# A change to a kernel

A Trainium2 kernel in raw Bass. Each change is traced through the code before it is run; then its result is given, and at the end why.

## The inputs

From the reference program:

~~~python
kernel_name = 'mk_seq_postln_d2_jaxref_r8_2ad373'
~~~

The reference program's inputs, by name, type and shape:

~~~text
L0_attn_x: float32 [1, 1024, 256]
L0_attn_Wq: float32 [16, 256, 16]
L0_attn_bq: float32 [16, 16]
L0_attn_Wk: float32 [16, 256, 16]
L0_attn_bk: float32 [16, 16]
L0_attn_Wv: float32 [16, 256, 16]
L0_attn_bv: float32 [16, 16]
L0_attn_Wo: float32 [256, 256]
L0_attn_bo: float32 [256]
L0_ffn_w_router: float32 [8, 256]
L0_ffn_wg: float32 [8, 128, 256]
L0_ffn_wu: float32 [8, 128, 256]
L0_ffn_wd: float32 [8, 256, 128]
L0_ffn_sw_gate: float32 [512, 256]
L0_ffn_sw_up: float32 [512, 256]
L0_ffn_sw_down: float32 [256, 512]
L0_ffn_gate_w: float32 [1, 256]
L1_attn_wq: float32 [256, 256]
L1_attn_wk: float32 [256, 256]
L1_attn_wv: float32 [256, 256]
L1_attn_wo: float32 [256, 256]
L1_ffn_Wg: float32 [256, 4]
L1_ffn_bg: float32 [4]
L1_ffn_W1: float32 [4, 256, 1024]
L1_ffn_W2: float32 [4, 1024, 256]
~~~

## The kernel

This version passes the check below. Parts that the changes do not touch are left out, as marked.

~~~python
from contextlib import ExitStack
import numpy as np
import concourse.bass as bass
from concourse import mybir
F32 = mybir.dt.float32
F32R = mybir.dt.float32r
BF16 = mybir.dt.bfloat16
ALU = mybir.AluOpType
ACT = mybir.ActivationFunctionType
AX = mybir.AxisListType
P = 128
T = 1024
D = 256
H = 16
HD = D // H
NT = T // P
KD = D // P
HALF = 512
# ... lines 19 to 27 left out
CAP = T // E1
MT1 = H1 // P
C_ID, C_CM, C_CMT, C_T8, C_T4, C_IOTA, C_SLOT, C_TRI, C_END = 0, 128, 256, 384, 448, 464, 720, 722, 850
ROWS = 3 * HD
SIDE = P // 2
# ... lines 33 to 39 stand in the diff
        self.nc, self.numbers = nc, []
    def __call__(self, name):
        sem = self.enter_context(self.nc.semaphore(name))
        self.numbers.append(sem.num)
        return sem
    def clear(self):
# ... lines 46 to 48 left out
        with self.nc.Block() as block:
            @block.sync
            def _(sp):
                for start, end in zip(starts, ends):
                    sp.sem_clear(range(start, end))
def product(pe, out, lhs, rhs, first, last):
    (lh, ll), (rh, rl) = lhs, rhs
    pe.matmul(out, lh, rl, start=first, stop=False, skip_group_check=True)
    pe.matmul(out, ll, rh, start=False, stop=False, skip_group_check=True)
    return pe.matmul(out, lh, rh, start=False, stop=last, skip_group_check=True)
def load_and_split(nc, mem, dram):
    with ExitStack() as ctx:
        sem = lambda name: mem["semaphore"](name)
# ... lines 62 to 65 left out
        x_high, w_high, low_done, preset = sem("x_high"), sem("w_high"), sem("low_done"), sem("preset")
        block = ctx.enter_context(nc.Block())
        @block.sync
        def _(sp):
            for k in range(KD):
                sp.dma_start(x_raw[:, k, :], dram["x_t"][:, k, :]).then_inc(x_in[k], 16)
            for n in range(2):
                sp.dma_start(w_raw[:, 2 * n:2 * n + 2, :], dram["w_attn"][:, 2 * n:2 * n + 2, :]).then_inc(w_in[n], 16)
            sp.dma_start(mem["consts"][:, :], dram["consts"]).then_inc(consts_in, 16)
            sp.dma_start(mem["bias_qk"][:, :], dram["bias_qk"]).then_inc(rest_in, 16)
            sp.dma_start(mem["bias_v"][:, :], dram["bias_v"].broadcast_to([P, D])).then_inc(rest_in, 16)
            sp.dma_start(mem["bias_o"][:, :], dram["bias_o"].broadcast_to([P, D])).then_inc(rest_in, 16)
            sp.dma_start(mem["bias_g"][:, :], dram["bias_g"].broadcast_to([P, E1])).then_inc(rest_in, 16)
            sp.wait_ge(rest_in, 16 * 4)
        @block.scalar
        def _(act):
            for k in range(KD):
                act.wait_ge(x_in[k], 16)
                act.activation(mem["xt_h"][:, k, :], x_raw[:, k, :], ACT.Copy).then_inc(x_high, 1)
            for n in range(2):
                w = slice(2 * n, 2 * n + 2)
                act.wait_ge(w_in[n], 16)
                act.activation(mem["wa_h"][:, w, :], w_raw[:, w, :], ACT.Copy).then_inc(w_high, 1)
        @block.gpsimd
        def _(pool):
            for side in range(2):
                rows = slice(side * SIDE + 32, (side + 1) * SIDE)
                pool.memset(mem["k_stack"][rows, :, :].bitcast(F32), 1.0).then_inc(preset, 1)
                pool.memset(mem["q_stack"][rows, :, :].bitcast(F32), 0.0).then_inc(preset, 1)
# ... lines 95 to 100 stand in the diff
                dve.wait_ge(x_high, k + 1)
                dve.tensor_tensor(mem["xt_l"][:, k, :], x_raw[:, k, :], mem["xt_h"][:, k, :].bitcast(F32),
                                  ALU.subtract).then_inc(low_done, 1)
            for n in range(2):
                w = slice(2 * n, 2 * n + 2)
# ... lines 106 to 112 stand in the diff
    causal, rope = layer == 0, layer == 1
# ... lines 114 to 120 stand in the diff
    def first_query(kt):
        return kt * P if causal else 0
    def query_tile(s):
        return NT - 1 - s % NT
    def keys_end(qt):
        return (qt + 1) * P if causal else T
# ... lines 127 to 130 left out
    with ExitStack() as ctx:
        sem = lambda name: mem["semaphore"](f"{name}_{layer}")
        sb = lambda name, shape, dt=F32: ctx.enter_context(nc.sbuf_tensor(f"{name}_{layer}", shape, dt))
        probs = sb("probs", [P, 4, T])
        part_rows = sb("part_rows", [P, 4, T], F32R)
# ... lines 136 to 146 stand in the diff
        written = [sem(f"written{m}") for m in range(2 * KD)]
        loaded = [sem(f"loaded{j}") for j in range(4)]
        max_loaded = [sem(f"max_loaded{j}") for j in range(4)]
# ... lines 150 to 158 stand in the diff
        def stack(name, h, rows):
            side, slot = h % 4 // 2, h % 2
# ... lines 161 to 166 stand in the diff
                t, m, _ = units[2 * g]
                rows, high, low = slice(m * P, (m + 1) * P), parts[:, g % 2, 0, :].bitcast(F32), parts[:, g % 2, 1, :].bitcast(F32)
                sp.wait_ge(low_ready, 2 * g + 2)
                sp.dma_start(scratch[t][rows, 0, :], high).then_inc(written[g], 16)
                sp.dma_start(scratch[t][rows, 1, :], high if t == "q" else low).then_inc(written[g], 16)
                sp.dma_start(scratch[t][rows, 2, :], low if t == "q" else high).then_inc(written[g], 16)
            def load_stacks(h):
                for name, t in (("q_stack", "q"), ("k_stack", "k")):
                    src = scratch[t][h * HD:(h + 1) * HD, :, :].rearrange("d l t -> (d l) t")
                    sp.dma_start(stack(name, h, slice(0, ROWS)).bitcast(F32), src).then_inc(loaded[h % 4], 16)
            def load_max(h):
                sp.wait_ge(max_ready, h + 1)
                for i in range(4):
                    dst = stack("q_stack", h, slice(TOP, SIDE)).bitcast(F32).rearrange("l (t i c) -> l t i c", i=4, c=32)[:, :, i, :]
                    sp.dma_start(dst, max_rows[32 * i:32 * i + 2 * NT, h % 2, :]).then_inc(max_loaded[h % 4], 16)
            if rope:
                sp.dma_start(tables, dram["rope"]).then_inc(extra_in, 16)
            else:
                sp.dma_start(mem["x"][:, :, :], dram["x_tok"]).then_inc(extra_in, 16)
            write_parts(0)
            write_parts(1)
            sp.wait_ge(written[0], 48)
            sp.wait_ge(written[1], 48)
            for h in range(4):
                load_stacks(h)
            write_parts(2)
            write_parts(3)
            load_max(0)
# ... lines 195 to 231 stand in the diff
                h, qt = s // NT, query_tile(s)
                parts_of = pieces(0, keys_end(qt))
                if n >= len(parts_of):
                    return
                a, b = parts_of[n]
                if n == 0:
                    if s % NT == 0:
                        pe.wait_ge(loaded[h % 4], 32 * (h // 4 + 1))
                    if s >= 2:
                        pe.wait_ge(scores_free, s - 1)
                mm = pe.matmul(scores_bank(s, a, b), stack("q_stack", h, slice(0, TOP))[:, qt * P:(qt + 1) * P],
                               stack("k_stack", h, slice(0, TOP))[:, a:b], start=True, stop=True)
                if n == len(parts_of) - 1:
                    mm.then_inc(scores_ready, 1)
            def transposed_scores(t, n):
                h, kt, at = t // NT, t % NT, st_number(t) + n
# ... lines 248 to 254 left out
                pe.matmul(bank(at % 3, 0, b - a), stack("k_stack", h, slice(0, SIDE))[:, kt * P:(kt + 1) * P],
                          stack("q_stack", h, slice(0, SIDE))[:, a:b], start=True, stop=True).then_inc(st_ready, 1)
            def times_v(t):
                h, kt = t // NT, t % NT
                first = kt if causal else 0
                if kt == 0 and h:
                    pe.wait_ge(sums_out, h)
                pe.wait_ge(exp_done, st_number(t + 1))
                if causal:
                    pe.wait_ge(masked, t + 1)
                for c in range(QUADS):
                    out = bank(7, h % 2 * (T // QUADS) + first * STRIP, (NT - first) * STRIP)
                    cols = probs[:, t % 4, :].rearrange("p (i c x) -> p c i x", c=QUADS, x=STRIP)[:, c, first:, :]
                    mm = pe.matmul(out[c * 2 * HD:(c + 1) * 2 * HD, :], v_ones[:, h, kt, :], cols,
# ... lines 269 to 289 stand in the diff
                    if t + 2 * NT < H * NT:
                        scores(t + 2 * NT, n)
# ... lines 292 to 299 stand in the diff
                g = u // 2
                act.wait_ge(unit_out, u + 1)
                if g >= 2 and n == 0:
# ... lines 303 to 313 stand in the diff
                    act.wait_ge(st_ready, at + 1)
                    act.activation(probs[:, t % 4, a:b], bank(at % 3, 0, b - a), ACT.Exp).then_inc(exp_done, 1)
# ... lines 316 to 322 stand in the diff
            act.wait_ge(written[3], 48)
            for t in range(H * NT):
# ... lines 325 to 331 stand in the diff
                g, n = u // 2, u % 2
                high, low = [parts[:, g % 2, l, n * HALF:(n + 1) * HALF] for l in range(2)]
                pool.wait_ge(high_ready, u + 1)
                pool.tensor_tensor(low, flat[:, u % 2, :], high.bitcast(F32), ALU.subtract).then_inc(low_ready, 1)
# ... lines 336 to 368 stand in the diff
                t, m, n = units[u]
# ... lines 370 to 376 stand in the diff
                    dve.tensor_scalar(dst, src, bias, scale, ALU.add, ALU.mult).then_inc(unit_out, 1)
                else:
                    cols = slice(n * HALF, (n + 1) * HALF)
                    if u == 0:
# ... lines 381 to 387 stand in the diff
                    dve.tensor_tensor(dst, dst, turned[:, u % 2, :], ALU.add).then_inc(unit_out, 1)
# ... lines 389 to 395 stand in the diff
                end = keys_end(qt)
                dve.wait_ge(scores_ready, s + 1)
                if causal:
                    dve.tensor_tensor_reduce(masked_scores[:, s % 2, 0:end], scores_bank(s, 0, end), mem["wide_mask"][:, T - end:T], 1.0, MASKED,
                                             ALU.add, ALU.max, row_max[:, h % 2, qt:qt + 1]).then_inc(scores_free, 1)
                else:
                    dve.tensor_reduce(row_max[:, h % 2, qt:qt + 1], scores_bank(s, 0, end), AX.X, ALU.max).then_inc(scores_free, 1)
            def finish_max(h):
                high, low = mem["max_parts"][:, 0:NT], mem["max_parts"][:, NT:2 * NT]
                dve.wait_ge(scores_free, (h + 1) * NT)
                dve.tensor_scalar(high, row_max[:, h % 2, :], -1.0, None, ALU.mult).then_inc(fin, 1)
                dve.wait_ge(fin, 2 * h + 1)
                dve.scalar_tensor_tensor(out=low, in0=row_max[:, h % 2, :], scalar=-1.0, in1=high.bitcast(F32),
                                         op0=ALU.mult, op1=ALU.subtract).then_inc(fin, 1)
                dve.wait_ge(fin, 2 * h + 2)
# ... lines 411 to 511 stand in the diff
    return borrowed(mem, 0, 2 * CW).rearrange("p (b c) -> p b c", b=2), borrowed(mem, 2 * CW, KD * NR0)
def experts_memory(mem):
    return borrowed(mem, 0, 2 * KD * H1).rearrange("p (b c) -> p b c", b=2), borrowed(mem, 2 * KD * H1, KD * E1)
class NormStage:
    def __init__(self, nc, ctx, mem, name, last=False):
        self.mem, self.last, self.count = mem, last, 0
        sb = lambda n, shape: ctx.enter_context(nc.sbuf_tensor(f"{n}_{name}", shape, F32))
        sem = lambda n: mem["semaphore"](f"{n}_{name}")
# ... lines 520 to 522 left out
        self.normed, self.turned, self.high, self.low = sem("normed"), sem("x_turned"), sem("xt_high"), sem("xt_low")
    def bank(self, n):
        return self.mem["ps"][:, (4 + n) * HALF:(5 + n) * HALF]
    def statistics(self, dve, t):
        self.count = norm_statistics(dve, self.stats, self.mv, self.mem["x"][:, t, :], t, self.step, self.count)
    def scalar(self, act):
        act.wait_ge(self.step, 2 * NT)
        act.activation(self.std[:, :], self.mv[:, :, 1], ACT.Sqrt, bias=self.mem["eps"][:, :]).then_inc(self.std_ready, 1)
        if not self.last:
            for n in range(4):
                k, g = n % 2, n // 2
                act.wait_ge(self.turned, n + 1)
                act.activation(self.mem["xt_h"][:, k, g * HALF:(g + 1) * HALF], self.bank(n), ACT.Copy).then_inc(self.high, 1)
    def tensor(self, pe):
        for n in range(4):
            k, g = n % 2, n // 2
            pe.wait_ge(self.normed, 4 * (g + 1))
            for t in range(4):
                mm = pe.transpose(self.bank(n)[:, t * P:(t + 1) * P], self.mem["x"][:, 4 * g + t, k * P:(k + 1) * P],
                                  self.mem["consts"][:, C_ID:C_ID + P])
            mm.then_inc(self.turned, 1)
    def vector(self, dve):
        x = self.mem["x"]
        dve.wait_ge(self.std_ready, 1)
        dve.reciprocal(self.rstd[:, :], self.std[:, :]).then_inc(self.rstd_ready, 1)
        dve.wait_ge(self.rstd_ready, 1)
        for t in range(NT):
            dve.tensor_scalar(x[:, t, :], x[:, t, :], self.mv[:, t, 0:1], self.rstd[:, t:t + 1],
                              ALU.subtract, ALU.mult).then_inc(self.normed, 1)
        if not self.last:
            for n in range(4):
                k, g = n % 2, n // 2
                dve.wait_ge(self.high, n + 1)
                xh = self.mem["xt_h"][:, k, g * HALF:(g + 1) * HALF]
                dve.tensor_tensor(self.mem["xt_l"][:, k, g * HALF:(g + 1) * HALF], self.bank(n), xh.bitcast(F32),
                                  ALU.subtract).then_inc(self.low, 1)
class Router:
    def __init__(self, nc, ctx, mem, name, columns, turned_bank, out, by_expert):
        self.mem, self.e, self.out, self.by_expert = mem, columns, out, by_expert
        self.rows = [mem["ps"][0:columns, (turned_bank + n) * HALF:(turned_bank + n + 1) * HALF] for n in range(2)]
        sb = lambda n, shape, dt=F32: ctx.enter_context(nc.sbuf_tensor(f"{n}_{name}", shape, dt))
        sem = lambda n: mem["semaphore"](f"{n}_{name}")
        self.high, self.low = sb("r_h", [P, KD * columns], F32R), sb("r_l", [P, KD * columns], F32R)
        self.high_ready, self.low_ready = sem("r_high"), sem("r_low")
        self.product_ready, self.product_out, self.logits_ready = sem("r_product"), sem("r_product_out"), sem("logits_ready")
    def products(self, pe):
        pe.wait_ge(self.low_ready, 1)
        for n in range(2):
            cols = slice(n * HALF, (n + 1) * HALF)
            for k in range(KD):
                r = slice(k * self.e, (k + 1) * self.e)
                mm = product(pe, self.rows[n], (self.high[:, r], self.low[:, r]),
                             (self.mem["xt_h"][:, k, cols], self.mem["xt_l"][:, k, cols]), k == 0, k == KD - 1)
            mm.then_inc(self.product_ready, 1)
    def turn(self, pe):
        for t in range(NT):
            if t % 4 == 0:
                pe.wait_ge(self.product_out, t // 4 + 1)
            mm = pe.transpose(self.out[:, t * self.e:(t + 1) * self.e], self.by_expert[:, t * P:(t + 1) * P],
                              self.mem["consts"][0:self.e, C_ID:C_ID + self.e])
        mm.then_inc(self.logits_ready, 1)
    def vector(self, dve, raw):
        dve.wait_ge(self.high_ready, 1)
        dve.tensor_tensor(self.low[:, :], raw, self.high[:, :].bitcast(F32), ALU.subtract).then_inc(self.low_ready, 1)
# ... lines 587 to 590 left out
class TopTwo:
    def __init__(self, nc, ctx, mem, name, experts, tri):
        self.mem, self.e, self.tri = mem, experts, tri
        sb = lambda n, shape: ctx.enter_context(nc.sbuf_tensor(f"{n}_{name}", shape, F32))
        sem = lambda n: mem["semaphore"](f"{n}_{name}")
# ... lines 596 to 602 left out
    def scalar(self, act):
        act.wait_ge(self.shift_ready, 1)
        act.activation(self.expd[:, :, :], self.shifted[:, :, :], ACT.Exp).then_inc(self.exp_ready, 1)
    def vector(self, dve):
        e, step = self.e, self.step
        flat = lambda a: a[:, :, :].rearrange("p t (e j) -> p t e j", j=e)
# ... lines 609 to 634 left out
def mixture_0(nc, mem, dram):
    ps, x, xt = mem["ps"], mem["x"], (mem["xt_h"], mem["xt_l"])
    with ExitStack() as ctx:
        sem = lambda name: mem["semaphore"](f"{name}_m0")
        sb = lambda name, shape, dt=F32: ctx.enter_context(nc.sbuf_tensor(f"{name}_m0", shape, dt))
        raw, r_raw = chunks_memory(mem)
# ... lines 641 to 656 left out
        norm = NormStage(nc, ctx, mem, "m0")
        block = ctx.enter_context(nc.Block())
        G, U = 0, 2
        def bank(b):
            return ps[:, b * HALF:(b + 1) * HALF]
# ... lines 662 to 664 left out
        def _(sp):
            sp.dma_start(w_next[:, :, :], dram["w_attn"][:, 4:10, :]).then_inc(next_in, 16)
            with sp.Fori(0, CH // 2 - 1) as i:
                for b in range(2):
                    sp.wait_ge(dn_low, i * 2 + (b + 1))
                    sp.dma_start(raw[:, b, :], dram["w_chunks0"][bass.ds(i * 2 + (b + 2), 1), :, :]
                                 .rearrange("c p n -> (c p) n")).then_inc(loaded[b], 16)
        @block.gpsimd
        def _(pool):
            def low(c, b, w, high, done):
                pool.wait_ge(high, c + 1)
                pool.tensor_tensor(w_l[:, b, w], raw[:, b, w], w_h[:, b, w].bitcast(F32), ALU.subtract).then_inc(done, 1)
            low(0, 0, UPW, up_high, up_low)
            with pool.Fori(0, CH // 2 - 1) as i:
                for b in range(2):
                    low(i * 2 + (b + 1), 1 - b, UPW, up_high, up_low)
                    low(i * 2 + b, b, DNW, dn_high, dn_low)
            low(CH - 1, 1, UPW, up_high, up_low)
            low(CH - 2, 0, DNW, dn_high, dn_low)
            low(CH - 1, 1, DNW, dn_high, dn_low)
            pool.wait_ge(next_high, 1)
            pool.tensor_tensor(mem["wa_l"][:, 4:10, :], w_next[:, :, :], mem["wa_h"][:, 4:10, :].bitcast(F32), ALU.subtract
                               ).then_inc(next_low, 1)
# ... lines 688 to 816 left out
def mixture_1(nc, mem, dram):
    ps, x, consts = mem["ps"], mem["x"], mem["consts"]
# ... lines 819 to 821 left out
    with ExitStack() as ctx:
        sem = lambda name: mem["semaphore"](f"{name}_m1")
        sb = lambda name, shape, dt=F32: ctx.enter_context(nc.sbuf_tensor(f"{name}_m1", shape, dt))
        raw, r_raw = experts_memory(mem)
# ... lines 826 to 833 left out
        before = sb("before", [P, NT, T], BF16)
# ... lines 835 to 847 left out
        preset, logits_out = sem("preset"), sem("logits_out")
# ... lines 849 to 857 left out
        back_ready, added, stored = sem("back_ready"), sem("added"), sem("stored")
        router = Router(nc, ctx, mem, "m1", E1, 2, ps[:, 0:NT * E1], score_row[0:E1, :])
        top = TopTwo(nc, ctx, mem, "m1", E1, C_T4)
        norm = NormStage(nc, ctx, mem, "m1", last=True)
        block = ctx.enter_context(nc.Block())
        def bank(b, a=0, n=HALF):
            return ps[:, b * HALF + a:b * HALF + a + n]
        LOGITS, ROW, DOWN, RANKS, XG, SMALL, UP = 0, 0, 1, 2, 4, 5, 6
        NQ = MT1 // 2
        @block.sync
        def _(sp):
            for e in range(1, E1):
                for n, done in ((0, w1_in), (1, w2_in)):
                    sp.wait_ge(w_low, 2 * (e - 1) + n + 1)
                    sp.dma_start(raw[:, n, :], dram["w_experts1"][e, n]).then_inc(done, 16)
            out = dram["out"].rearrange("(t p) d -> p t d", p=P)
            for t in range(0, NT, 2):
                sp.wait_ge(norm.normed, t + 2)
                sp.dma_start(out[:, t:t + 2, :], x[:, t:t + 2, :]).then_inc(stored, 16)
            sp.wait_ge(stored, 16 * (NT // 2))
        @block.gpsimd
        def _(pool):
            for e in range(E1):
                for n in range(2):
                    pool.wait_ge(w_high, 2 * e + n + 1)
                    at = 2 if n else e % 2
                    pool.tensor_tensor(w_l[:, at, :], raw[:, n, :], w_h[:, at, :].bitcast(F32), ALU.subtract
                                       ).then_inc(w_low, 1)
# ... lines 886 to 934 left out
        def _(pe):
# ... lines 936 to 983 left out
            for e in range(E1):
                pe.wait_ge(xgl_ready, e + 1)
                pe.wait_ge(w_low, 2 * e + 1)
                for q in range(NQ):
# ... lines 988 to 990 left out
                    for half in range(2):
                        for k in range(KD):
                            w = slice(k * H1 + (2 * q + half) * P, k * H1 + (2 * q + half + 1) * P)
                            mm = product(pe, bank(UP + q % 2, half * CAP, CAP), (w_h[:, e % 2, w], w_l[:, e % 2, w]),
# ... lines 995 to 1001 left out
                for s in range(ST):
                    for m in range(MT1):
# ... lines 1004 to 1006 left out
                        mm = product(pe, bank(DOWN, s * D, D), (g_h[:, g], g_l[:, g]),
# ... lines 1008 to 1011 left out
            for t in range(NT):
# ... lines 1013 to 1015 left out
                for e in range(E1):
                    for s in range(ST):
                        for y in y_parts:
                            mm = pe.matmul(bank(RANKS + t % 2, 0, D), one_hot_t[:, e, s, t * P:(t + 1) * P], y[:, e, s, :],
# ... lines 1020 to 1023 left out
        def _(dve):
# ... lines 1025 to 1049 left out
            def compare(e, a):
# ... lines 1051 to 1054 left out
                own, mine = slice(a * P, (a + 1) * P), score[:, a, e:e + 1]
# ... lines 1056 to 1098 left out
            for e in range(E1):
# ... lines 1100 to 1112 left out
                dve.tensor_tensor(scaled[:, :, :], bank(DOWN).rearrange("p (s d) -> p s d", s=ST),
                                  p_slot[:, e % 2, :].unsqueeze(2).broadcast_to([P, ST, D]), ALU.mult).then_inc(scaled_ready, 1)
                dve.wait_ge(yh_ready, e + 1)
                dve.tensor_tensor(y_parts[1][:, e, :, :], scaled[:, :, :], y_parts[0][:, e, :, :].bitcast(F32), ALU.subtract
# ... lines 1117 to 1119 left out
            for t in range(NT):
                dve.wait_ge(back_ready, t + 1)
                dve.tensor_tensor(x[:, t, :], bank(RANKS + t % 2, 0, D), x[:, t, :], ALU.add).then_inc(added, 1)
                dve.wait_ge(added, t + 1)
                norm.statistics(dve, t)
            norm.vector(dve)
def program(nc, dram):
# ... lines 1127 to 1132 stand in the diff
            return c.enter_context(nc.sbuf_tensor(name, shape, dt))
        mem = {
            "ps": ctx.enter_context(nc.psum_tensor("ps", [P, 8 * HALF], F32)),
            "x": sb(ctx, "x", [P, NT, D]),
            "xt_h": sb(ctx, "xt_h", [P, KD, T], F32R),
            "xt_l": sb(ctx, "xt_l", [P, KD, T], F32R),
            "y_sums": sb(ctx, "y_sums", [P, 3, KD, T]),
            "consts": sb(ctx, "consts", [P, C_END]),
            "eps": sb(ctx, "eps", [P, 1]),
            "bias_g": sb(ctx, "bias_g", [P, E1]),
        }
        with ExitStack() as heads:
            mem |= {
                "wide_mask": sb(heads, "wide_mask", [P, T]),
                "bias_qk": sb(heads, "bias_qk", [P, 4]),
                "bias_v": sb(heads, "bias_v", [P, D]),
                "bias_o": sb(heads, "bias_o", [P, D]),
                "wa_h": sb(heads, "wa_h", [P, 10, KD * D], F32R),
                "wa_l": sb(heads, "wa_l", [P, 10, KD * D], F32R),
                "q_stack": sb(heads, "q_stack", [P, 2, T], F32R),
                "k_stack": sb(heads, "k_stack", [P, 2, T], F32R),
                "v_ones": sb(heads, "v_ones", [P, H, NT, 2 * HD]),
                "row_max": sb(heads, "row_max", [P, 2, NT]),
                "max_parts": sb(heads, "max_parts", [P, 32], F32R),
            }
# ... lines 1158 to 1170 stand in the diff
    return w.reshape(k // P, P, n).transpose(1, 0, 2).reshape(P, -1)
def shape_constants():
    c = np.zeros((P, C_END), np.float32)
# ... lines 1174 to 1192 left out
def kernel(**inputs):
# ... lines 1194 to 1225 left out
    dram = {k: nc.dram_tensor(f"in_{k}", v.shape, F32, kind="ExternalInput").ap() for k, v in arrays.items()}
    dram["out"] = nc.dram_tensor("out", (T, D), F32, kind="ExternalOutput").ap()
# ... lines 1228 to 1230 left out
~~~

## The check

Each version is built for the chip and then run in the instruction-level simulator with its race detector on. The run must end, and the outputs must be finite and agree with the reference within bounds. A version can fail by a data race, a semaphore race, a deadlock, NaN or inf, wrong values, a read of memory that it has not written, or a refusal by the build. The simulator fills memory that was never written with NaN and refuses most reads of bytes that still belong to an earlier tile.

## Change 1, to the kernel above

~~~diff
--- before.py
+++ after.py
@@ -33,7 +33,7 @@
 TOP = SIDE - 2
 QUADS = P // (2 * HD)
 STRIP = P // QUADS
-WARM = (1, 3)
+GROUPS = ((0, H // 2), (H // 2, H - 2))
 class Semaphores(ExitStack):
     def __init__(self, nc):
         super().__init__()
@@ -95,6 +95,7 @@
         @block.vector
         def _(dve):
             dve.memset(mem["v_ones"][:, :, :, HD:2 * HD], 1.0).then_inc(preset, 1)
+            dve.memset(mem["wide_mask"][:, 0:T - P], 0.0).then_inc(preset, 1)
             dve.memset(mem["eps"][:, :], EPS).then_inc(preset, 1)
             dve.memset(mem["max_parts"][:, :].bitcast(F32), 0.0).then_inc(preset, 1)
             for k in range(KD):
@@ -106,7 +107,6 @@
                 dve.wait_ge(w_high, n + 1)
                 dve.tensor_tensor(mem["wa_l"][:, w, :], w_raw[:, w, :], mem["wa_h"][:, w, :].bitcast(F32),
                                   ALU.subtract).then_inc(low_done, 1)
-            dve.memset(mem["wide_mask"][:, 0:T - P], 0.0).then_inc(preset, 1)
             dve.wait_ge(consts_in, 16)
             dve.tensor_copy(mem["wide_mask"][:, T - P:T], mem["consts"][:, C_CM:C_CMT]).then_inc(low_done, 1)
 def attention(nc, mem, dram, layer):
@@ -114,7 +114,7 @@
     ps = mem["ps"]
     scratch = {"q": dram["q_parts"], "k": dram["k_parts"]}
     units = [(t, m, n) for m in range(KD) for t in "qk" for n in range(2)]
-    unit_bank, unit_after = (0, 2, 4, 6, 0, 2, 6, 0), (0, 0, 0, 0, 1, 2, 4, 5)
+    w_o = 9 if rope else 3
     w_at = {"q": 4, "qp": 5, "k": 6, "kp": 7, "v": 8} if rope else {"q": 0, "k": 1, "v": 2}
     def pieces(a, b):
         return [(c, min(c + HALF, b)) for c in range(a, b, HALF)]
@@ -136,11 +136,15 @@
         halves = lambda n: probs[:, n, :].rearrange("p (u c) -> p u c", u=2)
         flat, turned = halves(0), halves(1)
         parts = part_rows[:, :, :].rearrange("p (g l) t -> p g l t", l=2)
-        masked_scores = part_rows[:, 0:2, :].bitcast(F32)
+        masked_scores = mem["y_sums"][:, 1, :, :]
         tables = probs[:, 2:4, :]
+        yt_h, yt_l = part_rows[:, 0:2, :], part_rows[:, 2:4, :]
+        y_raw, normed, inverse = (mem["y_sums"][:, n, :, :] for n in range(3))
         v_ones, row_max = mem["v_ones"], mem["row_max"]
         max_rows = sb("max_rows", [P, 2, 32])
-        sums = sb("sums", [P, 2, T // QUADS])
+        sums, turned_sums, own = (sb(name, [P, 2, T // QUADS]) for name in ("sums", "turned_sums", "own"))
+        own_h, own_l = (sb(name, [P, 2, T // QUADS], F32R) for name in ("own_h", "own_l"))
+        shared_sums = sb("shared_sums", [P, H // KD * T // P])
         unit_ready, unit_out, high_ready, low_ready = sem("unit_ready"), sem("unit_out"), sem("high_ready"), sem("low_ready")
         rope_step = sem("rope_step")
         v_ready, v_out = sem("v_ready"), sem("v_out")
@@ -150,9 +154,15 @@
         scores_ready, scores_free, fin, max_ready = sem("scores_ready"), sem("scores_free"), sem("fin"), sem("max_ready")
         st_ready, exp_done, masked = sem("st_ready"), sem("exp_done"), sem("masked")
         pv_ready, sums_out, sums_written = sem("pv_ready"), sem("sums_out"), sem("sums_written")
-        stored = [sem("sums_stored0"), sem("sums_stored1")]
-        extra_in, recip_ready = sem("extra_in"), sem("sums_inverted")
-        biased = sem("x_biased")
+        stored = [sem("y_stored0"), sem("y_stored1")]
+        group_in, group_done = [sem("group0_in"), sem("group1_in")], sem("group_done")
+        group_out, inverse_in = [sem("group0_out"), sem("group1_out")], [sem("inverse0_in"), sem("inverse1_in")]
+        group_normed, group_high, group_low = sem("group_normed"), sem("group_high"), sem("group_low")
+        own_step, own_stored = sem("own_step"), sem("own_stored")
+        extra_in, biased = sem("extra_in"), sem("x_biased")
+        o_ready, o_out = sem("o_ready"), sem("o_out")
+        norm = NormStage(nc, ctx, mem, f"a{layer}")
+        mem["first_in"] = [sem("first0_in"), sem("first1_in"), sem("router_in")]
         block = ctx.enter_context(nc.Block())
         def bank(b, a=0, n=HALF):
             return ps[:, b * HALF + a:b * HALF + a + n]
@@ -161,6 +171,20 @@
             return mem[name][side * SIDE + rows.start:side * SIDE + rows.stop, slot, :]
         def scores_bank(s, a, b):
             return ps[:, (3 + 2 * (s % 2)) * HALF + a:(3 + 2 * (s % 2)) * HALF + b]
+        def store_heads(queue, h, transfers, signal, count):
+            rows = slice(h % 8 * HD, (h % 8 + 1) * HD)
+            for i in transfers:
+                c, (dst, src) = i % QUADS, ((yt_h, own_h), (yt_l, own_l))[i // QUADS]
+                queue.wait_ge(signal, count + i // QUADS)
+                queue.dma_start(by_tokens(dst[rows, 1, :].bitcast(F32))[:, c, :, :],
+                                src[c * 2 * HD:c * 2 * HD + HD, h % 2, :].bitcast(F32).rearrange("p (i x) -> p i x", x=STRIP)
+                                ).then_inc(own_stored, 16)
+        def out_bank(t):
+            return bank(3 + t // 2, t % 2 * D, D)
+        def by_strips(a):
+            return a.rearrange("p (c i x) -> p c i x", c=QUADS, x=STRIP)
+        def by_tokens(a):
+            return a.rearrange("p (i c x) -> p c i x", c=QUADS, x=STRIP)
         @block.sync
         def _(sp):
             def write_parts(g):
@@ -195,37 +219,67 @@
             load_max(1)
             sp.wait_ge(written[2], 48)
             sp.wait_ge(written[3], 48)
+            def group_flat(g):
+                heads = slice(GROUPS[g][0], GROUPS[g][1])
+                return dram["sum_rows"][heads].rearrange("h t -> (h t)").rearrange("(p x) -> p x", x=64)
+            def read_group(g):
+                sp.wait_ge(sums_written, 32 * GROUPS[g][1])
+                sp.dma_start(shared_sums[0:T * (GROUPS[g][1] - GROUPS[g][0]) // 64, :], group_flat(g)).then_inc(group_in[g], 16)
+            def write_group(g):
+                sp.wait_ge(group_done, g + 1)
+                sp.dma_start(group_flat(g), shared_sums[0:T * (GROUPS[g][1] - GROUPS[g][0]) // 64, :]).then_inc(group_out[g], 16)
+            def spread_group(g):
+                sp.wait_ge(group_out[g], 16)
+                for h in range(*GROUPS[g]):
+                    rows = slice(h % 8 * HD, (h % 8 + 1) * HD)
+                    sp.dma_start(inverse[rows, g, :], dram["sum_rows"][h:h + 1].broadcast_to([HD, T])).then_inc(inverse_in[g], 16)
             for h in range(H):
                 if h + 4 < H:
                     sp.wait_ge(st_ready, st_number((h + 1) * NT))
                     load_stacks(h + 4)
                 if h + 2 < H:
                     load_max(h + 2)
+                if h == 9:
+                    read_group(0)
+                if h == 11:
+                    write_group(0)
+                if h == 12:
+                    spread_group(0)
+            read_group(1)
+            write_group(1)
+            spread_group(1)
+            store_heads(sp, H - 2, range(2 * QUADS), own_step, 4)
+            store_heads(sp, H - 1, range(QUADS), own_step, 9)
             sp.wait_ge(extra_in, 16)
-            for k in range(KD):
-                sp.wait_ge(stored[k], 32 * H // KD)
+            sp.wait_ge(group_low, 2)
+            raw, r_raw = (chunks_memory if layer == 0 else experts_memory)(mem)
+            for n in range(2):
+                first = dram["w_chunks0"][n] if layer == 0 else dram["w_experts1"][0, n]
+                sp.dma_start(raw[:, n, :], first).then_inc(mem["first_in"][n], 16)
+                if n == 0:
+                    sp.dma_start(r_raw, dram[f"w_router{layer}"]).then_inc(mem["first_in"][2], 16)
         @block.tensor
         def _(pe):
             def unit(u):
                 t, m, n = units[u]
-                if unit_after[u]:
-                    pe.wait_ge(unit_out, unit_after[u])
+                if u >= 4:
+                    pe.wait_ge(unit_out, u - 3)
                 cols = slice(n * HALF, (n + 1) * HALF)
                 for r, name in enumerate([t, t + "p"][:1 + rope]):
                     for k in range(KD):
                         w = slice(k * D + m * P, k * D + (m + 1) * P)
-                        mm = product(pe, bank(unit_bank[u] + r),
+                        mm = product(pe, bank(2 * (u % 4) + r),
                                      (mem["wa_h"][:, w_at[name], w], mem["wa_l"][:, w_at[name], w]),
                                      (mem["xt_h"][:, k, cols], mem["xt_l"][:, k, cols]), k == 0, k == KD - 1)
                 mm.then_inc(unit_ready, 1)
             def project_v(t):
-                if t == 0:
-                    pe.wait_ge(unit_out, 3)
-                if t >= 2:
+                if t < 2:
+                    pe.wait_ge(unit_out, 5)
+                else:
                     pe.wait_ge(v_out, t - 1)
                 for k in range(KD):
                     toks, w = slice(t * P, (t + 1) * P), slice(k * D, (k + 1) * D)
-                    mm = product(pe, bank(4 + t % 2, 0, D), (mem["xt_h"][:, k, toks], mem["xt_l"][:, k, toks]),
+                    mm = product(pe, bank(t % 2, 0, D), (mem["xt_h"][:, k, toks], mem["xt_l"][:, k, toks]),
                                  (mem["wa_h"][:, w_at["v"], w], mem["wa_l"][:, w_at["v"], w]), k == 0, k == KD - 1)
                 mm.then_inc(v_ready, 1)
             def scores(s, n):
@@ -269,21 +323,20 @@
                                    start=kt == 0, stop=True, skip_group_check=True)
                 if kt == NT - 1:
                     mm.then_inc(pv_ready, 1)
-            def keep_warm():
-                pe.matmul(bank(7), mem["wa_h"][:, 0, 0:P], mem["xt_h"][:, 0, 0:HALF], start=True, stop=True)
-            for u in range(4):
+            def keep_warm(b, n):
+                pe.matmul(bank(b, 0, n), mem["wa_h"][:, 0, 0:P], mem["xt_h"][:, 0, 0:n], start=True, stop=True)
+            for u in range(8):
                 unit(u)
-            for t in range(NT):
-                project_v(t)
-            for u in range(4, 8):
-                unit(u)
-            pe.wait_ge(v_out, NT)
+            if not rope:
+                for t in range(NT):
+                    project_v(t)
             pe.wait_ge(unit_out, 8)
             for s in range(2 * NT):
                 scores(s, 0)
                 scores(s, 1)
-                for _ in range(WARM[layer]):
-                    keep_warm()
+                if rope and s % 2:
+                    project_v(s // 2)
+            pe.wait_ge(v_out, NT)
             for t in range(H * NT):
                 for n in range(2):
                     transposed_scores(t, n)
@@ -292,8 +345,27 @@
                 if t >= 3 and t % 2:
                     times_v(t - 3)
                     times_v(t - 2)
+                if causal and t + 2 * NT == H * NT:
+                    pe.wait_ge(scores_free, H * NT)
+                if causal and t + 2 * NT >= H * NT:
+                    keep_warm(3, D)
             times_v(H * NT - 2)
             times_v(H * NT - 1)
+            def project_out(t, k):
+                toks, w = slice(t * P, (t + 1) * P), slice(k * D, (k + 1) * D)
+                return product(pe, out_bank(t), (yt_h[:, k, toks], yt_l[:, k, toks]),
+                               (mem["wa_h"][:, w_o, w], mem["wa_l"][:, w_o, w]), k == 0 and t % 2 == 0, k == KD - 1)
+            pe.wait_ge(group_low, 1)
+            pe.wait_ge(scores_free, H * NT)
+            for t in range(NT):
+                project_out(t, 0)
+            for _ in range(6):
+                keep_warm(0, HALF)
+            pe.wait_ge(group_low, 2)
+            pe.wait_ge(own_stored, 2 * 16 * 2 * QUADS)
+            for t in range(NT):
+                project_out(t, 1).then_inc(o_ready, 1)
+            norm.tensor(pe)
         @block.scalar
         def _(act):
             for u, (t, m, n) in enumerate(units):
@@ -303,11 +375,11 @@
                     act.wait_ge(written[g - 2], 48)
                 act.activation(parts[:, g % 2, 0, n * HALF:(n + 1) * HALF], flat[:, u % 2, :], ACT.Copy
                                ).then_inc(high_ready, 1)
-                if rope and u == 3:
-                    for tile in range(NT):
-                        act.wait_ge(v_ready, tile + 1)
-                        act.activation(v_ones[:, :, tile, 0:HD], bank(4 + tile % 2, 0, D).rearrange("p (h d) -> p h d", d=HD),
-                                       ACT.Copy).then_inc(v_out, 1)
+            if rope:
+                for tile in range(NT):
+                    act.wait_ge(v_ready, tile + 1)
+                    act.activation(v_ones[:, :, tile, 0:HD], bank(tile % 2, 0, D).rearrange("p (h d) -> p h d", d=HD),
+                                   ACT.Copy).then_inc(v_out, 1)
             def exps(t):
                 for n, (a, b) in enumerate(st_pieces(t)):
                     at = st_number(t) + n
@@ -316,7 +388,7 @@
             def take_sums(h):
                 act.wait_ge(pv_ready, h + 1)
                 if h >= 2:
-                    act.wait_ge(sums_written, 16 * (h - 1))
+                    act.wait_ge(sums_written, 32 * (h - 1))
                 act.activation(sums[:, h % 2, :], bank(7, h % 2 * (T // QUADS), T // QUADS), ACT.Copy).then_inc(sums_out, 1)
             act.wait_ge(low_ready, 8)
             act.wait_ge(written[2], 48)
@@ -325,7 +397,8 @@
                 exps(t)
                 if t % NT == 1 and t > NT:
                     take_sums(t // NT - 1)
-            take_sums(H - 1)
+            store_heads(act, H - 1, range(QUADS, 2 * QUADS), own_step, 9)
+            norm.scalar(act)
         @block.gpsimd
         def _(pool):
             def unit_low(u):
@@ -336,33 +409,32 @@
             def write_sums(h):
                 pool.wait_ge(sums_out, h + 1)
                 pool.dma_start(dram["head_sums"][h], sums[:, h % 2, :]).then_inc(sums_written, 16)
+                pool.dma_start(dram["sum_rows"][h].rearrange("(c x) -> c x", c=QUADS), sums[HD:P:2 * HD, h % 2, :]
+                               ).then_inc(sums_written, 16)
             def load_sums(h):
-                pool.wait_ge(sums_written, 16 * (h + 1))
+                pool.wait_ge(sums_written, 32 * (h + 1))
                 src = dram["head_sums"][h].rearrange("(c n d) x -> n d c x", c=QUADS, d=HD)
-                for n in range(2):
-                    dst = mem["y_sums"][h % 8 * HD:(h % 8 + 1) * HD, 2 * n, h // 8, :].rearrange("p (c x) -> p c x", c=QUADS)
-                    pool.dma_start(dst, src[n]).then_inc(stored[h // 8], 16)
-            for u in range(4):
-                unit_low(u)
-            for u in range(4, 8):
-                pool.wait_ge(written[u // 2 - 2], 48)
-                unit_low(u)
+                dst = y_raw[h % 8 * HD:(h % 8 + 1) * HD, h // 8, :].rearrange("p (c x) -> p c x", c=QUADS)
+                pool.dma_start(dst, src[0]).then_inc(stored[h // 8], 16)
+            if rope:
+                for u in range(8):
+                    if u >= 4:
+                        pool.wait_ge(written[u // 2 - 2], 48)
+                    unit_low(u)
+            else:
+                pool.wait_ge(extra_in, 16)
+                for t in range(NT):
+                    pool.tensor_tensor(mem["x"][:, t, :], mem["x"][:, t, :], mem["bias_o"][:, :], ALU.add).then_inc(biased, 1)
             for t in range(H * NT):
                 h, kt = t // NT, t % NT
                 if causal:
                     pool.wait_ge(exp_done, st_number(t) + 1)
                     block_of = probs[:, t % 4, kt * P:(kt + 1) * P]
                     pool.affine_select(block_of, block_of, [[1, P]], ALU.is_ge, 0.0, base=0, channel_multiplier=-1).then_inc(masked, 1)
-                if h and kt == 3:
+                if h and kt == 3 and h < H - 1:
                     write_sums(h - 1)
-                if h and kt == 6:
+                if h and kt == 6 and h < H - 1:
                     load_sums(h - 1)
-            write_sums(H - 1)
-            load_sums(H - 1)
-            if layer == 0:
-                pool.wait_ge(extra_in, 16)
-                for t in range(NT):
-                    pool.tensor_tensor(mem["x"][:, t, :], mem["x"][:, t, :], mem["bias_o"][:, :], ALU.add).then_inc(biased, 1)
         @block.vector
         def _(dve):
             def unit_to_flat(u):
@@ -370,7 +442,7 @@
                 dve.wait_ge(unit_ready, u + 1)
                 if u >= 2:
                     dve.wait_ge(low_ready, u - 1)
-                src, dst = bank(unit_bank[u]), flat[:, u % 2, :]
+                src, dst = bank(2 * (u % 4)), flat[:, u % 2, :]
                 scale = HD ** -0.5 if t == "q" else 1.0
                 if not rope:
                     bias = mem["bias_qk"][:, 2 * (t == "k") + m:2 * (t == "k") + m + 1]
@@ -381,7 +453,7 @@
                         dve.wait_ge(extra_in, 16)
                     dve.scalar_tensor_tensor(out=dst, in0=src, scalar=scale, in1=tables[:, 0, cols],
                                              op0=ALU.mult, op1=ALU.mult).then_inc(rope_step, 1)
-                    dve.scalar_tensor_tensor(out=turned[:, u % 2, :], in0=bank(unit_bank[u] + 1), scalar=scale,
+                    dve.scalar_tensor_tensor(out=turned[:, u % 2, :], in0=bank(2 * (u % 4) + 1), scalar=scale,
                                              in1=tables[:, 1, cols], op0=ALU.mult, op1=ALU.mult
                                              ).then_inc(rope_step, 1)
                     dve.wait_ge(rope_step, 2 * u + 2)
@@ -389,7 +461,7 @@
             def v_to_sbuf(t):
                 dve.wait_ge(v_ready, t + 1)
                 heads = lambda a: a.rearrange("p (h d) -> p h d", d=HD)
-                dve.tensor_tensor(v_ones[:, :, t, 0:HD], heads(bank(4 + t % 2, 0, D)), heads(mem["bias_v"][:, :]), ALU.add
+                dve.tensor_tensor(v_ones[:, :, t, 0:HD], heads(bank(t % 2, 0, D)), heads(mem["bias_v"][:, :]), ALU.add
                                   ).then_inc(v_out, 1)
             def tile_max(s):
                 h, qt = s // NT, query_tile(s)
@@ -411,101 +483,73 @@
                 if h >= 2:
                     dve.wait_ge(max_loaded[(h - 2) % 4], 64 * ((h - 2) // 4 + 1))
                 dve.transpose(max_rows[:, h % 2, :], mem["max_parts"][:, :].bitcast(F32)).then_inc(max_ready, 1)
-            for u in range(4):
+            def unit_low(u):
+                g, n = u // 2, u % 2
+                high, low = [parts[:, g % 2, l, n * HALF:(n + 1) * HALF] for l in range(2)]
+                dve.wait_ge(high_ready, u + 1)
+                if g >= 2:
+                    dve.wait_ge(written[g - 2], 48)
+                dve.tensor_tensor(low, flat[:, u % 2, :], high.bitcast(F32), ALU.subtract).then_inc(low_ready, 1)
+            for u in range(8):
                 unit_to_flat(u)
+                if not rope and u:
+                    unit_low(u - 1)
             if not rope:
+                unit_low(7)
                 for t in range(NT):
                     v_to_sbuf(t)
-            for u in range(4, 8):
-                unit_to_flat(u)
-            if causal:
-                dve.wait_ge(written[2], 48)
-                dve.wait_ge(written[3], 48)
+            def invert_group(g):
+                rows = slice(0, T * (GROUPS[g][1] - GROUPS[g][0]) // 64)
+                dve.wait_ge(group_in[g], 16)
+                dve.reciprocal(shared_sums[rows, :], shared_sums[rows, :]).then_inc(group_done, 1)
             for h in range(H):
                 for s in range(h * NT, (h + 1) * NT):
                     tile_max(s)
                 finish_max(h)
-            dve.wait_ge(stored[0], 32 * H // KD)
-            dve.reciprocal(mem["y_sums"][:, 2, 0, :], mem["y_sums"][:, 2, 0, :]).then_inc(recip_ready, 1)
+                if h == 12:
+                    invert_group(0)
+            def group(g, rows):
+                dve.wait_ge(stored[g], 16 * (rows.stop // HD))
+                dve.wait_ge(inverse_in[g], 16 * (rows.stop // HD))
+                dve.tensor_tensor(by_tokens(normed[rows, g, :]), by_strips(y_raw[rows, g, :]), by_strips(inverse[rows, g, :]), ALU.mult
+                                  ).then_inc(group_normed, 1)
+                dve.wait_ge(group_normed, g + 1)
+                dve.tensor_copy(yt_h[rows, g, :], normed[rows, g, :]).then_inc(group_high, 1)
+                dve.wait_ge(group_high, g + 1)
+                dve.tensor_tensor(yt_l[rows, g, :], normed[rows, g, :], yt_h[rows, g, :].bitcast(F32), ALU.subtract
+                                  ).then_inc(group_low, 1)
+            def own_head(h, src):
+                n, count = h % 2, 5 * (h - (H - 2))
+                dve.stream_shuffle(turned_sums[:, n, :], src, [HD + i % HD for i in range(2 * HD)]).then_inc(own_step, 1)
+                dve.wait_ge(own_step, count + 1)
+                dve.reciprocal(turned_sums[:, n, :], turned_sums[:, n, :]).then_inc(own_step, 1)
+                dve.wait_ge(own_step, count + 2)
+                dve.tensor_tensor(own[:, n, :], src, turned_sums[:, n, :], ALU.mult).then_inc(own_step, 1)
+                dve.wait_ge(own_step, count + 3)
+                dve.tensor_copy(own_h[:, n, :], own[:, n, :]).then_inc(own_step, 1)
+                dve.wait_ge(own_step, count + 4)
+                dve.tensor_tensor(own_l[:, n, :], own[:, n, :], own_h[:, n, :].bitcast(F32), ALU.subtract).then_inc(own_step, 1)
+            group(0, slice(0, P))
+            invert_group(1)
+            dve.wait_ge(sums_out, H - 1)
+            own_head(H - 2, sums[:, (H - 2) % 2, :])
+            group(1, slice(0, P - 2 * HD))
+            dve.wait_ge(pv_ready, H)
+            own_head(H - 1, bank(7, (H - 1) % 2 * (T // QUADS), T // QUADS))
+            dve.wait_ge(extra_in, 16)
+            if not rope:
+                dve.wait_ge(biased, NT)
+            for t in range(NT):
+                dve.wait_ge(o_ready, t // 2 * 2 + 2)
+                dve.tensor_tensor(mem["x"][:, t, :], out_bank(t), mem["x"][:, t, :], ALU.add).then_inc(o_out, 1)
+                dve.wait_ge(o_out, t + 1)
+                norm.statistics(dve, t)
+            norm.vector(dve)
 def norm_statistics(dve, stats, mv, rows, t, step, count):
     dve.bn_stats(stats[:, t % 2, :], rows).then_inc(step, 1)
     dve.wait_ge(step, count + 1)
     dve.bn_aggr(mv[:, t, :], stats[:, t % 2, :]).then_inc(step, 1)
     return count + 2
-def output_projection(nc, mem, dram, layer):
-    ps, x = mem["ps"], mem["x"]
-    y_sums, exp_sums = mem["y_sums"][:, 0, :, :], mem["y_sums"][:, 2, :, :]
-    w_o = 3 if layer == 0 else 9
-    with ExitStack() as ctx:
-        sem = lambda name: mem["semaphore"](f"{name}_{layer}")
-        sb = lambda name, shape, dt=F32: ctx.enter_context(nc.sbuf_tensor(f"{name}_{layer}", shape, dt))
-        yt_h, yt_l = sb("yt_h", [P, KD, T], F32R), sb("yt_l", [P, KD, T], F32R)
-        recip_ready = sem("recip_ready")
-        y_ready, high_ready, low_ready = sem("y_ready"), sem("y_high"), sem("y_low")
-        normed = mem["y_sums"][:, 1, :, :]
-        o_ready, o_out = sem("o_ready"), sem("o_out")
-        norm = NormStage(nc, ctx, mem, f"a{layer}")
-        mem["first_in"] = [sem("first0_in"), sem("first1_in"), sem("router_in")]
-        block = ctx.enter_context(nc.Block())
-        @block.sync
-        def _(sp):
-            sp.wait_ge(low_ready, 4)
-            raw, r_raw = (chunks_memory if layer == 0 else experts_memory)(mem)
-            for n in range(2):
-                first = dram["w_chunks0"][n] if layer == 0 else dram["w_experts1"][0, n]
-                sp.dma_start(raw[:, n, :], first).then_inc(mem["first_in"][n], 16)
-                if n == 0:
-                    sp.dma_start(r_raw, dram[f"w_router{layer}"]).then_inc(mem["first_in"][2], 16)
-        def quarter(a, n):
-            k, g = n % 2, n // 2
-            return a[:, k, g * HALF:(g + 1) * HALF]
-        def strips(a, n):
-            k, g = n % 2, n // 2
-            return a[:, k, :].rearrange("p (c i x) -> p c i x", c=QUADS, x=STRIP)[:, :, 4 * g:4 * g + 4, :]
-        def in_strips(a, n):
-            return quarter(a, n).rearrange("p (i c x) -> p c i x", c=QUADS, x=STRIP)
-        def out_bank(t):
-            return ps[:, (2 + t % 2) * HALF:(2 + t % 2) * HALF + D]
-        @block.tensor
-        def _(pe):
-            for t in range(NT):
-                if t % 4 == 0:
-                    pe.wait_ge(low_ready, 2 + 2 * (t // 4))
-                if t >= 2:
-                    pe.wait_ge(o_out, t - 1)
-                toks = slice(t * P, (t + 1) * P)
-                for k in range(KD):
-                    w = slice(k * D, (k + 1) * D)
-                    mm = product(pe, out_bank(t), (yt_h[:, k, toks], yt_l[:, k, toks]),
-                                 (mem["wa_h"][:, w_o, w], mem["wa_l"][:, w_o, w]), k == 0, k == KD - 1)
-                mm.then_inc(o_ready, 1)
-            norm.tensor(pe)
-        @block.scalar
-        def _(act):
-            for n in range(4):
-                act.wait_ge(y_ready, n + 1)
-                act.activation(quarter(yt_h, n), quarter(normed, n), ACT.Copy).then_inc(high_ready, 1)
-            norm.scalar(act)
-        @block.gpsimd
-        def _(pool):
-            for n in range(4):
-                pool.wait_ge(high_ready, n + 1)
-                pool.tensor_tensor(quarter(yt_l, n), quarter(normed, n), quarter(yt_h, n).bitcast(F32), ALU.subtract
-                                   ).then_inc(low_ready, 1)
-        @block.vector
-        def _(dve):
-            for g in range(2):
-                dve.reciprocal(strips(exp_sums, 2 * g + 1), strips(exp_sums, 2 * g + 1)).then_inc(recip_ready, 1)
-                for n in (2 * g, 2 * g + 1):
-                    if n % 2:
-                        dve.wait_ge(recip_ready, g + 1)
-                    dve.tensor_tensor(in_strips(normed, n), strips(y_sums, n), strips(exp_sums, n), ALU.mult).then_inc(y_ready, 1)
-            for t in range(NT):
-                dve.wait_ge(o_ready, t + 1)
-                dve.tensor_tensor(x[:, t, :], out_bank(t), x[:, t, :], ALU.add).then_inc(o_out, 1)
-                dve.wait_ge(o_out, t + 1)
-                norm.statistics(dve, t)
-            norm.vector(dve)
 def borrowed(mem, start, width):
     return mem["y_sums"][:, :, :, :].rearrange("p n k t -> p (n k t)")[:, start:start + width]
 def chunks_memory(mem):
@@ -1127,6 +1171,7 @@
     dram = dict(dram)
     for t in "qk":
         dram[f"{t}_parts"] = nc.dram_tensor(f"{t}_parts", (D, 3, T), F32, kind="Internal").ap()
+    dram["sum_rows"] = nc.dram_tensor("sum_rows", (H, T), F32, kind="Internal").ap()
     dram["head_sums"] = nc.dram_tensor("head_sums", (H, P, T // QUADS), F32, kind="Internal").ap()
     with ExitStack() as ctx:
         def sb(c, name, shape, dt=F32):
@@ -1158,13 +1203,11 @@
             with Semaphores(nc) as mem["semaphore"]:
                 load_and_split(nc, mem, dram)
                 attention(nc, mem, dram, 0)
-                output_projection(nc, mem, dram, 0)
                 mixture_0(nc, mem, dram)
                 mem["semaphore"].clear()
             last = ctx.enter_context(Semaphores(nc))
             mem["semaphore"] = last
             attention(nc, mem, dram, 1)
-            output_projection(nc, mem, dram, 1)
         mixture_1(nc, mem, dram)
 def contraction_first(w):
     k, n = w.shape
~~~

### Trace

1. The hunks, in order.
- `GROUPS` replaces `WARM`: heads 0-7 and 8-13.
- The `wide_mask` memset moves earlier on VectorE.
- `w_o` is added; unit banks become `2 * (u % 4)`.
- `masked_scores` moves to `y_sums[:, 1]`. `yt_h`, `yt_l` alias `part_rows`; `y_raw`, `normed`, `inverse` are `y_sums` slots 0, 1, 2. New tiles: `turned_sums`, `own`, `own_h`, `own_l`, `shared_sums`.
- New semaphores `group_*`, `inverse_in`, `own_step`, `own_stored`; `NormStage` moves in.
- `store_heads`, `out_bank` (banks 3-6).
- SP: read, write and spread of group sums through `sum_rows`; first weight loads.
- PE: V in banks 0-1, `keep_warm`, `project_out`.
- ACT: V copies, `take_sums`, half of the head-15 stores.
- Pool: two DMAs in `write_sums`, one in `load_sums`.
- DVE: `unit_low`, `group`, `own_head`, residual add.
- `output_projection` is removed; `sum_rows` is declared.

2. Shapes. HD = 16, QUADS = 4, STRIP = 32, `T // QUADS` = 256. `shared_sums` is `[P, H // KD * T // P]` = [128, 64]. Group 0 uses 1024·8/64 = 128 rows, group 1 uses 96. Both fit, and 96 equals `P - 2 * HD` in `group(1, ...)`.

3. PSUM banks of the projections. Unit 4 waits `unit_out >= 1` and reuses banks 0-1 of unit 0; unit 7 waits 4 and reuses banks 6-7 of unit 3. `project_v(0)` and `(1)` wait `unit_out >= 5`, the DVE read of unit 4 in banks 0-1. Later tiles wait `v_out >= t - 1`. `transposed_scores` writes banks 0-2 after `pe.wait_ge(v_out, NT)`. With rope, V runs beside `scores`, in banks 3-6, which are disjoint.

4. DVE order without rope: flat(0), flat(1), low(0), flat(2), and so on. flat(2) waits `low_ready >= 1`, posted by low(0) just before it; low(0) waits `high_ready >= 1`, which ACT posts after `unit_out >= 1`. low(4) waits `written[0] >= 48`, which needs `low_ready >= 2`, already posted. No cycle forms.

5. `sums_written`, increments. `write_sums(h)` issues two DMAs, each `.then_inc(sums_written, 16)`, for h = 0 to 13 (`h < H - 1`, argument `h - 1`). The total is 448. Every wait is a multiple of 32:
- `load_sums(h)` waits 32(h+1) on Pool, before `write_sums(h+1)` is issued by the same queue. Only the 2(h+1) DMAs so far can fill it.
- `take_sums(h)` waits 32(h-1): 32 for h = 2, 416 for h = 14.
- `read_group(0)` waits 256, `read_group(1)` waits 448.

Can a later DMA fill one of these counts while an earlier one is in flight? The Trainium skill, page DMA: Bandwidth & Descriptors, warns that two DMAs in flight on one semaphore can do this. For `take_sums(2)`, 32 is heads 0's pair; head 1's pair is issued only after `load_sums(0)` saw 32. For `read_group(0)`, head 8's pair follows `load_sums(7)`, which saw 256. The value therefore passes through exactly 32(h+1) with all earlier DMAs landed. Head 13's pair is the last, so 448 is the final count.

6. Group 0 chain. SP at h = 9 has waited `st_ready >= st_number(80)` and `max_ready >= 12`, then waits 256, posted by `write_sums(7)` at Pool's t = 67 once `take_sums(7)` ran at t = 65. DVE inverts after `finish_max(12)`. SP at h = 11 waits `max_ready >= 14`, then `group_done >= 1`, posted between heads 12 and 13. `finish_max(14)` needs `max_loaded` of head 12, loaded at h = 10. `spread_group(0)` at h = 12 follows `load_max(14)`, and `load_max(15)` follows it. Each wait is met by earlier work.

7. `shared_sums` reuse. `read_group(1)` writes it after `spread_group(0)` waited `group_out[0] >= 16`, the completed read by `write_group(0)`. `write_group(1)` rewrites `sum_rows[8:14]` after `group_done >= 2`, which follows `group_in[1]`. Ordered.

8. `group` counts. `stored[0]`: heads 0-7, 8·16 = 128 = `16 * (128 // 16)`. `stored[1]`: heads 8-13, 96. `inverse_in` gives 128 and 96 likewise. All are final totals.

9. Aliases. `normed[:, 0]` overwrites `masked_scores` slot 0, written by `tile_max`; `finish_max(15)` waited `scores_free >= 128` on DVE first. `yt_h`, `yt_l` overwrite `parts`: SP waits `written[2]` and `written[3]` before it issues the spreads, and DVE waits `inverse_in`. The head stores write `part_rows` rows 96-127, slots 1 and 3, disjoint from rows 0-95 of `group(1)`.

10. Bank 7 at the end. `times_v` of head 14 posts `pv_ready` 15; ACT reads the bank at t = 121. `times_v(120)`, issued at t = 123, waits `sums_out >= 15`. `own_head(15)` reads after `pv_ready >= 16`. `norm.tensor` writes bank 7 after `normed >= 8`, posted later on DVE. `own_head(14)` reads `sums[:, 0]` after `sums_out >= 15`, and nothing rewrites it.

11. `own_step`. Head 14 posts 1-5, head 15 posts 6-10. `store_heads(sp, 14, ..., 4)` waits 4 for `own_h` and 5 for `own_l`. For head 15 SP waits 9; ACT has `i // QUADS` = 1 and waits 10. Sixteen DMAs give `own_stored` = 256, the PE's wait `2 * 16 * 2 * QUADS`. The shuffle mask `HD + i % HD` maps each 32-partition quadrant to its rows 16-31, the sums from the ones columns, so no zero row is inverted. `own` is in token order (i, x) per strip c, as `by_tokens` expects.

12. `project_out` flags. Tiles t and t+1 share bank `3 + t // 2` on columns 0-255 and 256-511. `first` holds only for k = 0 with t even. The Trainium skill, page PSUM — Partial Sum Buffer, states that this clears the bits of the whole bank, so the odd tile's first matmul overwrites and later ones add. `keep_warm(0, HALF)` writes bank 0 only. Its last ACT readers are the exps: `times_v(127)` waited `exp_done` for them all. `keep_warm(3, D)` follows `scores_free >= 128`, as does pass k = 0.

13. Residual add. `o_ready >= t // 2 * 2 + 2` means both tiles of the bank are complete: t = 0 waits 2, t = 7 waits 8. The norm's transposes into banks 4-6 wait `normed >= 4`, after `std_ready`, after all eight adds. `biased >= NT` orders Pool's bias writes to `x`.

14. Borrowed weights. SP loads `raw` over `y_sums` after `group_low >= 2`; `group(1)` is the last user of slots 0-2. `own_head(15)` touches none of them.

15. Space. New tiles add 5·2048 + 256 bytes per partition in `attention`; the total cannot be formed. Bass's checks on `stream_shuffle` with a PSUM source and on the float32r views are not among the printed lines.

16. Weighing. Every count in steps 3-14 resolves, and no unordered pair was found. The riskiest new accesses are the shared-bank accumulation, closed by `k == 0 and t % 2 == 0`, and the two-DMA `sums_written`, closed by the wait in `load_sums`. A build refusal from step 15 is the main remaining possibility. The forecast is a pass.

Verdict before the run: it passes the check (chance of passing: 66 in 100).

### Result

The version passed the check. It also gave the right result on a Trainium2 chip.

## Why change 1 passed

A near version failed with a data race:

~~~text
PsumBankConflict: PSUM bank conflict (core 0): DVE READ(ps) and the earlier PE WRITE(ps) both use PSUM bank 3, partitions 0-31, and nothing orders them: the earlier instruction is PE instruction #1044 and engine DVE is only synchronized with PE instructions through #1041.
Prior Instruction I-1992 :  PE Matmult out=[dt.float32@ps_set+1792:[[4096, 128], [1, 256]]] in=[dt.float32r@wa_h_set+1792:[[5120, 128], [1, 256]], dt.float32r@part_rows_0_set+1152:[[4096, 128], [1, 128]]] start_tensor_calc=False stop_tensor_calc=True tile_size=(128, 128) tile_position=(0, 0)  update:S[o_ready_0]++1
[cut]
~~~

From that version to this one:

~~~diff
--- before.py
+++ after.py
@@ -541,5 +541,5 @@
                 dve.wait_ge(biased, NT)
             for t in range(NT):
-                dve.wait_ge(o_ready, t + 1)
+                dve.wait_ge(o_ready, t // 2 * 2 + 2)
                 dve.tensor_tensor(mem["x"][:, t, :], out_bank(t), mem["x"][:, t, :], ALU.add).then_inc(o_out, 1)
                 dve.wait_ge(o_out, t + 1)
~~~

The output projection packs two token tiles into one PSUM bank: `bank(3 + t // 2, t % 2 * D, D)` puts tile 0 in columns 0-255 and tile 1 in columns 256-511 of bank 3. The Trainium skill, page PSUM — Partial Sum Buffer, gives the deciding rule: two engines on one bank and quadrant at once collide even on disjoint columns, so the guard goes by bank, not by address.

The line that keeps it right is `dve.wait_ge(o_ready, t // 2 * 2 + 2)`. Tiles 0 and 1 wait for 2, tiles 6 and 7 for 8, so both tiles of a bank are complete before VectorE reads it.

The near version waited `t + 1`. VectorE read tile 0 after one increment while TensorE could still write tile 1. The message names that write: I-1992, 256 columns wide, in bank 3, at offset 1792 = 3·512 + 256, which is `out_bank(1)`, carrying the `o_ready_0` increment. The PE instruction is #1044 and DVE was synchronized through #1041; the gap of three equals the three matmuls of one `product`. The read itself is cut from the message, but #1041 is then the last matmul of tile 0, so DVE had seen `o_ready` reach 1 only, which fits the residual add at t = 0. By the same page, the chip would raise a collision error if the two accesses overlapped in time, and could return wrong data (not run).

The trace in hindsight. The forecast was right. Step 13 decided it: `o_ready >= t // 2 * 2 + 2` was read as both tiles of the bank complete, 2 for t = 0 and 8 for t = 7. Step 15 miscounted: `sums` existed before the change, so the new tiles `turned_sums`, `own`, `own_h`, `own_l` and `shared_sums` add 4·2048 + 256 bytes per partition, not 5·2048 + 256, besides the tiles of `NormStage`. Step 13 was loose on one count: the transposes into banks 4 and 5 wait `normed >= 4`, while those into bank 6 wait `normed >= 8`. Neither slip changes the verdict. Step 16 did not list this wait among the riskiest accesses, though the near version broke exactly there. Step 12's "waited `exp_done` for them all" rested on `st_number`, which is left out, and step 13's "after all eight adds" rested on the printed `act.wait_ge(self.step, 2 * NT)` without quoting it. The result settles step 15: the space sufficed, and the build accepted `stream_shuffle` from PSUM and the float32r views.

To carry over. When a change packs two matmul outputs into column halves of one PSUM bank, check that the reader's wait covers the last matmul into that bank, not only the one into the half it reads, or that the later matmuls into the other half wait for that read.
